# A change to a kernel

A Trainium2 kernel in raw Bass. Each change is traced through the code before it is run; then its result is given, and at the end why.

## The inputs

From the reference program:

~~~python
kernel_name = 'mk_recurrent_d1_jaxref_r4_983f5b'
_drawn_inputs = setup_inputs
def setup_inputs(seed: int=0):
    np.random.seed(seed)
    _w = jnp.asarray
    def _L0_attn_setup():
        import jax, jax.numpy as jnp
        import numpy as np
        N_HEADS = 16
        WINDOW = 128
        EPS = 1e-06
        NEG_INF = -1e+30
        def _l2norm(t):
            n = jnp.sqrt(jnp.sum(t * t, axis=-1, keepdims=True))
            return t / jnp.maximum(n, EPS)
        key = jax.random.key(seed)
        ks = jax.random.split(key, 5)
        B, T, D = (2, 512, 256)
        scale = 1.0 / np.sqrt(D)
        return {'x': jax.random.normal(ks[0], (B, T, D), dtype=jnp.float32), 'Wq': jax.random.normal(ks[1], (D, D), dtype=jnp.float32) * scale, 'Wk': jax.random.normal(ks[2], (D, D), dtype=jnp.float32) * scale, 'Wv': jax.random.normal(ks[3], (D, D), dtype=jnp.float32) * scale, 'Wo': jax.random.normal(ks[4], (D, D), dtype=jnp.float32) * scale}
    _L0_attn_in = _L0_attn_setup()
    def _L0_ffn_setup():
        import jax, jax.numpy as jnp
        import numpy as np
        BLOCK = 16
        _GRID = jnp.array([0.0, 0.5, 1.0, 1.5, 2.0, 3.0, 4.0, 6.0], dtype=jnp.float32)
        _MID = jnp.array([0.25, 0.75, 1.25, 1.75, 2.5, 3.5, 5.0], dtype=jnp.float32)
        def fp4_quant_dequant(x):
            shape = x.shape
            xb = x.reshape(shape[:-1] + (shape[-1] // BLOCK, BLOCK))
            scale = jnp.max(jnp.abs(xb), axis=-1, keepdims=True) / 6.0
            scale = jnp.maximum(scale, jnp.float32(1e-12))
            xn = xb / scale
            idx = jnp.searchsorted(_MID, jnp.abs(xn))
            q = _GRID[idx] * jnp.sign(xn) * scale
            return q.reshape(shape)
        def fp4_linear(x, w):
            xq = fp4_quant_dequant(x)
            wq = fp4_quant_dequant(w)
            return jnp.einsum('bsk,nk->bsn', xq, wq)
        key = jax.random.key(seed)
        k1, k2, k3, k4 = jax.random.split(key, 4)
        H, I = (256, 704)
        x = jax.random.normal(k1, (4, 1024, H), dtype=jnp.float32)
        w_gate = jax.random.normal(k2, (I, H), dtype=jnp.float32) * 0.02
        w_up = jax.random.normal(k3, (I, H), dtype=jnp.float32) * 0.02
        w_down = jax.random.normal(k4, (H, I), dtype=jnp.float32) * 0.02
        return {'x': x, 'w_gate': w_gate, 'w_up': w_up, 'w_down': w_down}
    _L0_ffn_in = _L0_ffn_setup()
    _d = {'L0_attn_x': _L0_attn_in['x'], 'L0_attn_Wq': _L0_attn_in['Wq'], 'L0_attn_Wk': _L0_attn_in['Wk'], 'L0_attn_Wv': _L0_attn_in['Wv'], 'L0_attn_Wo': _L0_attn_in['Wo'], 'L0_ffn_w_gate': _L0_ffn_in['w_gate'], 'L0_ffn_w_up': _L0_ffn_in['w_up'], 'L0_ffn_w_down': _L0_ffn_in['w_down']}
    _x0 = _d['L0_attn_x']
    _d['L0_attn_x'] = jax.random.normal(jax.random.fold_in(jax.random.key(seed), 1), (2, 2048, 256), dtype=_x0.dtype)
    del _x0
    return _d
def setup_inputs(seed=0):
    import zlib
    import numpy as np
    out = dict(_drawn_inputs(seed))
    spreads = {}
    factors = {'L0_attn_Wq': 8.0,
     'L0_attn_Wk': 8.0,
     'L0_attn_Wv': 8.0,
     'L0_attn_Wo': 8.0,
     'L0_ffn_w_gate': 8.0,
     'L0_ffn_w_up': 8.0,
     'L0_ffn_w_down': 8.0}
    for name, (base, spread) in spreads.items():
        noise = np.random.default_rng([zlib.crc32(name.encode()), seed]).standard_normal(out[name].shape)
        drawn = base * np.exp(spread * noise) if base else spread * noise
        out[name] = jnp.asarray(drawn.astype(out[name].dtype))
    for name, factor in factors.items():
        out[name] = (out[name] * factor).astype(out[name].dtype)
    return out
~~~

## The kernel

This version passes the check below. Lines that stand in the diff are not repeated here, as marked.

~~~python
import math
from contextlib import ExitStack
import numpy as np
import concourse.bass as bass
from concourse import mybir
F32, F32R, F16, I32 = mybir.dt.float32, mybir.dt.float32r, mybir.dt.float16, mybir.dt.int32
ALU = mybir.AluOpType
ACT = mybir.ActivationFunctionType
AX = mybir.AxisListType.X
P = 128
BATCH, SEQ, D = 2, 2048, 256
HEADS, HD = 16, 16
FF = 704
QB = 16
TILES = BATCH * SEQ // P
TPB = SEQ // P
KT = D // P
FT = math.ceil(FF / P)
FP = FT * P
HALF = FF // 2
GU_ROWS = 2 * FF // P
LN_EPS, NORM_EPS, SCALE_MIN = 1e-5, 1e-6, 1e-12
STEP_BITS = 0x40800000
MAGIC_A, MAGIC_B = 1.5 * 2**21, 1.5 * 2**22
TIE = 1.0 + 2.0**-22
RSQRT_SEED = 1597463007.0
BIAS_CENTRE = 80
X_GROUP = 4
# ... lines 29 to 34 stand in the diff
        def sb(name, shape, dt=F32):
            return ctx.enter_context(nc.sbuf_tensor(name, shape, dt))
        def sem(name):
            return ctx.enter_context(nc.semaphore(name))
        x_all = sb("x_all", [P, X_RING, D])
        ident = sb("ident", [P, P])
        ident16 = sb("ident16", [P, P], F16)
        wproj = [sb(f"wproj_{p}", [P, KT, 4 * D], F32R) for p in ("hi", "lo")]
        wgu = [sb(f"wgu_{p}", [P, KT, 2 * FF], F32R) for p in ("hi", "lo")]
        wdn = [sb(f"wdn_{p}", [P, FT, D], F32R) for p in ("hi", "lo")]
        keyfac = sb("keyfac", [P, 2, HEADS])
        probs = [sb(f"probs{i}", [P, HEADS // GRP, GRP, 2, P]) for i in range(P_BUFS)]
        q_slots = sb("q_slots", [P, Q_SLOTS, HEADS // 2, P], F16)
        k_slots = sb("k_slots", [P, K_SLOTS, HEADS // 2, P], F16)
        vals = sb("vals", [P, V_SLOTS, 2, HEADS, 32])
        qk_stack = sb("qk_stack", [P, 2 * HEADS, 4, HD], F16)
        qk_sq = sb("qk_sq", [P, 2 * HEADS, HD])
        qk_unit = sb("qk_unit", [P, 2 * HEADS, HD])
        stats = sb("stats", [P, 6])
        moments = [sb(f"moments{i}", [P, 2]) for i in range(3)]
        NS = 2 * HEADS + 1
        ss = sb("ss", [P, NS])
        rsq = [sb(f"rsq{i}", [P, NS]) for i in range(2)]
        newton = sb("newton", [P, NS])
        rstd = sb("rstd", [P, 3])
        xn = [sb(f"xn{i}", [P, D]) for i in range(2)]
        xq = [sb(f"xq{i}", [P, D]) for i in range(2)]
        class Scratch:
            def __init__(self, tag, width):
                self.amax = sb(f"{tag}_amax", [P, width // QB])
                self.scale = sb(f"{tag}_scale", [P, width // QB])
                self.wide = sb(f"{tag}_wide", [P, width // QB])
                self.rscale = sb(f"{tag}_rscale", [P, width // QB])
                self.norm = sb(f"{tag}_norm", [P, width])
                self.magic = sb(f"{tag}_magic", [P, width])
        sx, sh = Scratch("sx", D), Scratch("sh", FF)
        xnT = [[sb(f"xnT{p}{i}", [P, KT, P], F32R) for p in ("hi", "lo")] for i in range(2)]
        xqT = [[sb(f"xqT{p}{i}", [P, KT, P], F32R) for p in ("hi", "lo")] for i in range(2)]
        gate = [sb(f"gate{i}", [P, HALF]) for i in range(2)]
        h_raw = [sb(f"h_raw{i}", [P, FF]) for i in range(2)]
        h_q = [sb(f"h_q{i}", [P, FP]) for i in range(2)]
        hT = [sb(f"hT_{p}", [P, FT, P], F32R) for p in ("hi", "lo")]
        ffn_gate = [sb(f"ffn_gate{i}", [P, D]) for i in range(3)]
        pv_t = sb("pv_t", [P, HEADS // 4, P])
        den = sb("den", [P, HEADS])
        att = sb("att", [P, D])
# ... lines 81 to 122 stand in the diff
        def blocks(ap):
# ... lines 124 to 144 stand in the diff
              [k("bits")], k("magic"))
            step(mul, lambda e: e.tensor_tensor(norm, norm, magic, ALU.add), [k("magic")], k("up"))
            step(mul, lambda e: e.tensor_tensor(norm, norm, magic, ALU.subtract), [k("up")], k("grid"))
            step(mul, lambda e: e.tensor_tensor(blocks(dst), blocks(norm), per_block(scale, n), ALU.mult),
# ... lines 149 to 163 stand in the diff
            for kt in range(kts):
                for i, j in terms:
                    first, last = n == 0, n == kts * 3 - 1
                    pe(lambda e, i=i, j=j, kt=kt, first=first, last=last:
# ... lines 168 to 189 stand in the diff
        xg = lambda i: (x_all[:, i * X_GROUP % X_RING:i * X_GROUP % X_RING + X_GROUP, :],
                        x_d[i * X_GROUP * P:(i + 1) * X_GROUP * P, :].rearrange("(t p) d -> p t d", p=P))
        load("x0", *xg(0))
        load("ident", ident[:], ident_d)
# ... lines 194 to 210 stand in the diff
        load("wd", stage_dn.rearrange("p (r f) -> p r f", f=FF), wd_d.rearrange("(r p) f -> p r f", p=P))
# ... lines 212 to 297 stand in the diff
            own, prev = j % Q_SLOTS, (j - 1) % Q_SLOTS
# ... lines 299 to 350 stand in the diff
                            start=part == 0, stop=part == 1 or last),
# ... lines 352 to 493 stand in the diff
            @block.vector
            def _(e): emit("dve", e)
            @block.scalar
            def _(e): emit("act", e)
            @block.gpsimd
            def _(e): emit("pool", e)
            @block.sync
            def _(e):
                emit("sync", e)
                for i in range(Y_BUFS):
                    e.wait_ge(s_store[i], 16 * len(range(i, TILES, Y_BUFS)))
def kernel(L0_attn_x, L0_attn_Wq, L0_attn_Wk, L0_attn_Wv, L0_attn_Wo, L0_ffn_w_gate, L0_ffn_w_up, L0_ffn_w_down):
    import concourse.bacc as bacc
    from concourse.bass_utils import run_bass_kernel_spmd
    slopes = 2.0 ** (-8.0 * np.linspace(0.0, 1.0, HEADS))
    offset = np.arange(P)[:, None, None] + P * np.arange(2)[None, :, None] - BIAS_CENTRE
    arrays = {
        "x": np.ascontiguousarray(L0_attn_x).reshape(BATCH * SEQ, D),
        "wproj": np.ascontiguousarray(np.concatenate(
            [np.asarray(w).T for w in (L0_attn_Wq, L0_attn_Wk, L0_attn_Wv, L0_attn_Wo)], axis=1)),
        "wg": np.ascontiguousarray(L0_ffn_w_gate),
        "wu": np.ascontiguousarray(L0_ffn_w_up),
        "wd": np.ascontiguousarray(L0_ffn_w_down),
        "key_factors": np.exp(-slopes * offset).astype(np.float32),
        "identity": np.eye(P, dtype=np.float32),
    }
    nc = bacc.Bacc("TRN2", target_bir_lowering=False, num_devices=1)
    aps = [nc.dram_tensor(n, v.shape, mybir.dt.from_np(v.dtype), kind="ExternalInput").ap() for n, v in arrays.items()]
    out = nc.dram_tensor("out", (BATCH * SEQ, D), F32, kind="ExternalOutput").ap()
    build(nc, *aps, out)
    r = run_bass_kernel_spmd(nc, [arrays], core_ids=[0])
    return r.results[0]["out"].reshape(BATCH, SEQ, D)
~~~

## The check

Each version is built for the chip and then run in the instruction-level simulator with its race detector on. The run must end, and the outputs must be finite and agree with the reference within bounds. A version can fail by a data race, a semaphore race, a deadlock, NaN or inf, wrong values, a read of memory that it has not written, or a refusal by the build. The simulator fills memory that was never written with NaN and refuses most reads of bytes that still belong to an earlier tile.

## Change 1, to the kernel above

~~~diff
--- before.py
+++ after.py
@@ -29,6 +29,7 @@
 X_RING = 16
 P_BUFS, Q_SLOTS, K_SLOTS, V_SLOTS, Y_BUFS, X_LOADS = 3, 4, 2, 4, 3, TILES // X_GROUP
 GRP = 4
+BANKS = 6
 def build(nc, x_d, wproj_d, wg_d, wu_d, wd_d, keyfac_d, ident_d, out_d):
     ctx = ExitStack()
     with ctx:
@@ -81,42 +82,50 @@
         attT = [sb(f"attT_{p}", [P, KT, P], F32R) for p in ("hi", "lo")]
         y = [sb(f"y{i}", [P, D]) for i in range(Y_BUFS)]
         stage = [b[:].rearrange("p a b c d -> p (a b c d)") for b in probs]
-        sc = [ctx.enter_context(nc.psum_tensor(f"scores{i}", [P, 2, 2, 2, P], F32)) for i in range(2)]
-        bank = [ctx.enter_context(nc.psum_tensor(f"bank{i}", [P, 512], F32)) for i in range(4)]
+        sc = ctx.enter_context(nc.psum_tensor("scores", [P, 2, 2, 2, P], F32))
+        bank = [ctx.enter_context(nc.psum_tensor(f"bank{i}", [P, 512], F32)) for i in range(BANKS)]
         ENG = {"pe": nc.tensor, "dve": nc.vector, "act": nc.scalar, "pool": nc.gpsimd}
         esem = {e: sem(f"s_{e}") for e in ENG}
         s_load = {n: sem(f"s_load_{n}") for n in
                   ["wproj", "wg", "wu", "wd", "keyfac", "ident", *[f"x{i}" for i in range(X_LOADS)]]}
         s_store = [sem(f"s_store{i}") for i in range(Y_BUFS)]
+        at = {("load", n): (s, 16) for n, s in s_load.items()}
         steps = {e: [] for e in [*ENG, "sync"]}
-        count = {e: 0 for e in ENG}
-        at = {}
-        for n, s in s_load.items():
-            at[("load", n)] = (s, 16)
+        fresh = {e: [] for e in ENG}
         def step(eng, fn, waits=(), name=None):
-            inc = None
-            if name is not None:
-                if eng != "sync":
-                    count[eng] += 1
-                    at[name] = (esem[eng], count[eng])
-                    inc = (esem[eng], 1)
-            steps[eng].append((fn, list(waits), inc))
+            fresh[eng].append((fn, [w for w in waits if w is not None], name))
+        def settle(order=None):
+            for eng, queued in fresh.items():
+                groups, group = {}, []
+                for s in queued:
+                    group.append(s)
+                    if s[2] is not None:
+                        assert s[2][0] not in groups or not order
+                        groups.setdefault(s[2][0], []).extend(group)
+                        if not (order and eng in order):
+                            steps[eng] += group
+                        group = []
+                assert not group
+                if order and eng in order:
+                    for label in order[eng].split():
+                        steps[eng] += groups.pop(label, [])
+                    assert not groups, (eng, list(groups))
+                queued.clear()
         def emit(eng, engine):
-            for fn, waits, inc in steps[eng]:
+            for fn, waits, name in steps[eng]:
                 for w in waits:
-                    if w is not None:
-                        engine.wait_ge(*at[w])
+                    engine.wait_ge(*at[w])
                 ins = fn(engine)
-                if inc:
-                    ins.then_inc(*inc)
+                if eng in ENG and name is not None:
+                    ins.then_inc(esem[eng], 1)
         def v(fn, waits=(), name=None): step("dve", fn, waits, name)
         def a(fn, waits=(), name=None): step("act", fn, waits, name)
         def g(fn, waits=(), name=None): step("pool", fn, waits, name)
         def pe(fn, waits=(), name=None): step("pe", fn, waits, name)
-        bank_reader = [None] * 4
+        bank_reader = [None] * BANKS
         turn = [0]
         def take(last_reader):
-            b = turn[0] % 4
+            b = turn[0] % BANKS
             turn[0] += 1
             free, bank_reader[b] = bank_reader[b], last_reader
             return bank[b], free
@@ -124,21 +133,20 @@
             return ap.rearrange("p (n b) -> p n b", b=QB)
         def per_block(ap, n):
             return ap.rearrange("p (n o) -> p n o", o=1).to_broadcast([P, n, QB])
-        def quantise(tag, src, dst, s, width, src_ready, dst_free, mul, fill=()):
+        def quantise(tag, t, src, dst, s, src_ready, dst_free, mul):
+            width = src.shape[1]
             n = width // QB
             amax, scale, wide, rscale = (z[:, 0:n] for z in (s.amax, s.scale, s.wide, s.rscale))
             norm, magic = s.norm[:, 0:width], s.magic[:, 0:width]
-            k = lambda w: (w, *tag)
+            k = lambda w: (f"{w}.{tag}", t)
             v(lambda e: e.tensor_reduce(amax, blocks(src), AX, ALU.max, apply_absolute_value=True),
-              [src_ready, dst_free if dst is src else None, s.free], k("amax"))
+              [src_ready, s.free], k("amax"))
             v(lambda e: e.tensor_scalar(scale, amax, 1.0 / 6.0, SCALE_MIN, ALU.mult, ALU.max),
               [k("amax")], k("scale"))
             v(lambda e: e.tensor_scalar(wide, scale, TIE, None, ALU.mult), [k("scale")], k("wide"))
             v(lambda e: e.reciprocal(rscale, wide), [k("wide")], k("rscale"))
             step(mul, lambda e: e.tensor_tensor(blocks(norm), blocks(src), per_block(rscale, n), ALU.mult),
                  [k("rscale")], k("norm"))
-            for f in fill:
-                f()
             v(lambda e: e.tensor_scalar(magic.bitcast(I32), norm.bitcast(I32), STEP_BITS, None,
                                         ALU.bitwise_and), [k("norm")], k("bits"))
             a(lambda e: e.activation(magic, magic, ACT.Copy, bias=MAGIC_B, scale=MAGIC_A),
@@ -149,15 +157,16 @@
                  [k("grid"), dst_free], k("q"))
             s.free = k("q")
         sx.free = sh.free = None
-        def transpose_split(tag, srcs, hi, lo, src_ready, dst_free, cols):
-            b, free = take(("lo", *tag))
+        def transpose_split(tag, t, srcs, hi, lo, src_ready, dst_free):
+            cols = P * len(srcs)
+            b, free = take((f"lo.{tag}", t))
             for j, s in enumerate(srcs):
-                last = j == len(srcs) - 1
                 pe(lambda e, j=j, s=s: e.transpose(b[:, j * P:(j + 1) * P], s, ident[:]),
-                   [*src_ready, ("load", "ident"), free] if j == 0 else (), ("tr", *tag) if last else None)
-            a(lambda e: e.activation(hi, b[:, 0:cols], ACT.Copy), [("tr", *tag), dst_free], ("hi", *tag))
+                   [*src_ready, ("load", "ident"), free] if j == 0 else (),
+                   (f"tr.{tag}", t) if j == len(srcs) - 1 else None)
+            a(lambda e: e.activation(hi, b[:, 0:cols], ACT.Copy), [(f"tr.{tag}", t), dst_free], (f"hi.{tag}", t))
             v(lambda e: e.tensor_tensor(lo, b[:, 0:cols], hi.bitcast(F32), ALU.subtract),
-              [("hi", *tag), dst_free], ("lo", *tag))
+              [(f"hi.{tag}", t)], (f"lo.{tag}", t))
         def product(out, lhs, rhs, lo, hi, kts, waits, name, free):
             terms = [(0, 0), (0, 1), (1, 0)]
             n = 0
@@ -168,22 +177,24 @@
                        e.matmul(out, lhs[i][:, kt, :], rhs[j][:, kt, lo:hi], start=first, stop=last),
                        [*waits, free] if first else (), name if last else None)
                     n += 1
-        def rsqrt(tag, src, n, ready):
-            k = lambda w: (w, *tag)
-            r0, r1, t = rsq[0][:, 0:n], rsq[1][:, 0:n], newton[:, 0:n]
+        def rsqrt(tag, t, src, n, ready):
+            k = lambda w: (f"{w}.{tag}", t)
+            r0, r1, tmp = rsq[0][:, 0:n], rsq[1][:, 0:n], newton[:, 0:n]
             v(lambda e: e.tensor_scalar(r0.bitcast(I32), src.bitcast(I32), -0.5, RSQRT_SEED,
                                         ALU.mult, ALU.add), ready, k("seed"))
             cur, other, prev = r0, r1, k("seed")
             for i in range(3):
-                v(lambda e, c=cur: e.tensor_tensor(t, c, c, ALU.mult), [prev], k(f"sq{i}"))
-                v(lambda e: e.scalar_tensor_tensor(t, t, -0.5, src, ALU.mult, ALU.mult),
+                v(lambda e, c=cur: e.tensor_tensor(tmp, c, c, ALU.mult), [prev], k(f"sq{i}"))
+                v(lambda e: e.scalar_tensor_tensor(tmp, tmp, -0.5, src, ALU.mult, ALU.mult),
                   [k(f"sq{i}")], k(f"hx{i}"))
-                v(lambda e, c=cur, o=other: e.scalar_tensor_tensor(o, t, 1.5, c, ALU.add, ALU.mult),
+                v(lambda e, c=cur, o=other: e.scalar_tensor_tensor(o, tmp, 1.5, c, ALU.add, ALU.mult),
                   [k(f"hx{i}")], k(f"it{i}"))
                 cur, other, prev = other, cur, k(f"it{i}")
             return cur, prev
+        def sync(fn, waits=()):
+            steps["sync"].append((fn, list(waits), None))
         def load(name, dst, src, waits=()):
-            steps["sync"].append((lambda e: e.dma_start(dst, src).then_inc(s_load[name], 16), list(waits), None))
+            sync(lambda e: e.dma_start(dst, src).then_inc(s_load[name], 16), waits)
         stage_raw = stage[0][:, 0:GU_ROWS * D]
         stage_dn = stage[2][:, 0:2 * FF]
         stage_proj = stage[2][:, 2 * FF:2 * FF + KT * 4 * D]
@@ -194,17 +205,10 @@
         half_rows = FF // P
         rest = FF - half_rows * P
         raw_t = stage_raw.rearrange("p (r d) -> p r d", d=D)
-        steps["sync"].append((lambda e: e.dma_start(
-            raw_t[:, 0:half_rows, :], wg_d[0:half_rows * P, :].rearrange("(r p) d -> p r d", p=P)
-            ).then_inc(s_load["wg"], 16), [], None))
-        steps["sync"].append((lambda e: e.dma_start(
-            raw_t[0:rest, half_rows, :], wg_d[half_rows * P:FF, :]).then_inc(s_load["wg"], 16), [], None))
-        steps["sync"].append((lambda e: e.dma_start(
-            raw_t[rest:P, half_rows, :], wu_d[0:P - rest, :]).then_inc(s_load["wu"], 16), [], None))
-        steps["sync"].append((lambda e: e.dma_start(
-            raw_t[:, half_rows + 1:GU_ROWS, :],
-            wu_d[P - rest:FF, :].rearrange("(r p) d -> p r d", p=P)
-            ).then_inc(s_load["wu"], 16), [], None))
+        load("wg", raw_t[:, 0:half_rows, :], wg_d[0:half_rows * P, :].rearrange("(r p) d -> p r d", p=P))
+        load("wg", raw_t[0:rest, half_rows, :], wg_d[half_rows * P:FF, :])
+        load("wu", raw_t[rest:P, half_rows, :], wu_d[0:P - rest, :])
+        load("wu", raw_t[:, half_rows + 1:GU_ROWS, :], wu_d[P - rest:FF, :].rearrange("(r p) d -> p r d", p=P))
         at[("load", "wg")] = (s_load["wg"], 32)
         at[("load", "wu")] = (s_load["wu"], 32)
         load("wproj", stage_proj.rearrange("p (k n) -> p k n", k=KT), wproj_d.rearrange("(k p) n -> p k n", p=P))
@@ -212,86 +216,84 @@
         load("keyfac", keyfac[:], keyfac_d)
         for i in range(1, X_RING // X_GROUP):
             load(f"x{i}", *xg(i))
-        g(lambda e: e.memset(qk_stack[:, :, 3, :], 0.0), (), ("pad_stack",))
-        g(lambda e: e.memset(vals[:, :, :, :, HD:32], 0.0), (), ("pad_vals",))
+        g(lambda e: e.memset(qk_stack[:, :, 3, :], 0.0), (), ("pad_stack", 0))
+        g(lambda e: e.memset(vals[:, :, :, :, HD:32], 0.0), (), ("pad_vals", 0))
         for i in range(2):
             g(lambda e, i=i: e.memset(h_q[i][:, FF:FP], 0.0), (), ("pad_h", i))
-        v(lambda e: e.tensor_copy(ident16[:], ident[:]), [("load", "ident")], ("ident16",))
+            g(lambda e, i=i: e.memset(wdn[i][:, FT - 1, :].bitcast(F32), 0.0), (), ("pad_wdn", i))
+        v(lambda e: e.tensor_copy(ident16[:], ident[:]), [("load", "ident")], ("ident16", 0))
         for s in range(V_SLOTS):
             v(lambda e, s=s: e.tensor_copy(vals[:, s, :, :, HD], keyfac[:]),
-              [("pad_vals",), ("load", "keyfac")], ("ones", s))
+              [("pad_vals", 0), ("load", "keyfac")], ("ones", s))
+        def since(t, name):
+            return (name, t) if 0 <= t < TILES else None
+        flat = lambda z: z[:].rearrange("p k n -> p (k n)")
+        per_head = lambda z, n: z.rearrange("p (h o) -> p h o", o=1).to_broadcast([P, n, HD])
         def ln_stats(t):
-            v(lambda e: e.bn_stats(stats[:], x_all[:, t % X_RING, :]), [("load", f"x{t // X_GROUP}"), ("moments", t - 1) if t else None],
-              ("stats", t))
-            v(lambda e: e.bn_aggr(moments[t % 3][:], stats[:]), [("stats", t)], ("moments", t))
-        def ln_var(t):
-            v(lambda e: e.tensor_scalar(ss[:, 2 * HEADS:NS], moments[t % 3][:, 1:2], LN_EPS, None, ALU.add),
+            m = moments[t % 3]
+            v(lambda e: e.bn_stats(stats[:], x_all[:, t % X_RING, :]),
+              [("load", f"x{t // X_GROUP}"), since(t - 1, "moments")], ("stats", t))
+            v(lambda e: e.bn_aggr(m[:], stats[:]), [("stats", t)], ("moments", t))
+            v(lambda e: e.tensor_scalar(ss[:, 2 * HEADS:NS], m[:, 1:2], LN_EPS, None, ALU.add),
               [("moments", t)], ("var", t))
+        def keep_rstd(t, r, ready):
+            v(lambda e: e.tensor_copy(rstd[:, t % 3:t % 3 + 1], r), [ready], ("rstd", t))
         def x_norm(t):
             m = moments[t % 3]
-            v(lambda e: e.tensor_scalar(xn[t % 2][:], x_all[:, t % X_RING, :], m[:, 0:1], rstd[:, t % 3:t % 3 + 1],
-                                        ALU.subtract, ALU.mult),
-              [("rstd", t), ("tr", "xn", t - 2) if t > 1 else None], ("xn", t))
-            quantise(("x", t), xn[t % 2][:], xq[t % 2][:], sx, D, ("xn", t),
-                     ("tr", "xq", t - 2) if t > 1 else None, "dve")
+            v(lambda e: e.tensor_scalar(xn[t % 2][:], x_all[:, t % X_RING, :], m[:, 0:1],
+                                        rstd[:, t % 3:t % 3 + 1], ALU.subtract, ALU.mult),
+              [("rstd", t), since(t - 2, "tr.xn")], ("xn", t))
+            quantise("x", t, xn[t % 2][:], xq[t % 2][:], sx, ("xn", t), since(t - 2, "tr.xq"), "dve")
         def x_transposes(t):
-            flat = lambda z: z[:].rearrange("p k n -> p (k n)")
-            gone = t > 1
-            transpose_split(("xn", t), [xn[t % 2][:, k * P:(k + 1) * P] for k in range(KT)],
-                            *map(flat, xnT[t % 2]), [("xn", t)], ("v_mm", t - 2) if gone else None, D)
-            transpose_split(("xq", t), [xq[t % 2][:, k * P:(k + 1) * P] for k in range(KT)],
-                            *map(flat, xqT[t % 2]), [("q", "x", t)], ("up_mm", t - 2, 1) if gone else None, D)
+            transpose_split("xn", t, [xn[t % 2][:, k * P:(k + 1) * P] for k in range(KT)],
+                            *map(flat, xnT[t % 2]), [("xn", t)], since(t - 2, "v_mm"))
+            transpose_split("xq", t, [xq[t % 2][:, k * P:(k + 1) * P] for k in range(KT)],
+                            *map(flat, xqT[t % 2]), [("q.x", t)], since(t - 2, "up_mm1"))
         def projections(t):
             xT = xnT[t % 2]
             b, free = take(("unit", t))
-            product(b[:], xT, wproj, 0, 2 * D, KT, [("lo", "xn", t), ("wproj_lo",)], ("qk_mm", t), free)
+            product(b[:], xT, wproj, 0, 2 * D, KT, [("lo.xn", t), ("lo.wproj", KT - 1)], ("qk_mm", t), free)
             bv, free = take(("v_next", t))
             product(bv[:, 0:D], xT, wproj, 2 * D, 3 * D, KT, (), ("v_mm", t), free)
             qk = b[:].rearrange("p (h d) -> p h d", d=HD)
-            a(lambda e: e.activation(qk_sq[:], qk, ACT.Square),
-              [("qk_mm", t), ("ss", t - 1) if t else None], ("qk_sq", t))
+            a(lambda e: e.activation(qk_sq[:], qk, ACT.Square), [("qk_mm", t), since(t - 1, "ss")], ("qk_sq", t))
             v(lambda e: e.tensor_reduce(ss[:, 0:2 * HEADS], qk_sq[:], AX, ALU.add), [("qk_sq", t)], ("ss_raw", t))
             v(lambda e: e.tensor_scalar(ss[:, 0:2 * HEADS], ss[:, 0:2 * HEADS], NORM_EPS**2, None, ALU.max),
               [("ss_raw", t)], ("ss", t))
-            if t + 2 < TILES:
+            more = t + 2 < TILES
+            if more:
                 ln_stats(t + 2)
-                ln_var(t + 2)
-            n = NS if t + 2 < TILES else 2 * HEADS
-            r, done = rsqrt(("rs", t), ss[:, 0:n], n, [("ss", t), ("var", t + 2) if t + 2 < TILES else None])
-            if t + 2 < TILES:
-                c = (t + 2) % 3
-                v(lambda e: e.tensor_copy(rstd[:, c:c + 1], r[:, 2 * HEADS:NS]), [done], ("rstd", t + 2))
+            n = NS if more else 2 * HEADS
+            r, done = rsqrt("rs", t, ss[:, 0:n], n, [("ss", t), since(t + 2, "var")])
+            if more:
+                keep_rstd(t + 2, r[:, 2 * HEADS:NS], done)
             unit = qk_unit[:]
-            v(lambda e: e.tensor_tensor(unit, qk, r[:, 0:2 * HEADS].rearrange("p (h o) -> p h o", o=1)
-                                        .to_broadcast([P, 2 * HEADS, HD]), ALU.mult),
-              [done, ("hi_b", t - 1) if t else None], ("unit", t))
-            old = ("kT_mm", t - 1) if t else None
-            a(lambda e: e.activation(qk_stack[:, :, 0, :], unit, ACT.Copy), [("unit", t), old], ("hi_s", t))
-            v(lambda e: e.tensor_tensor(qk_stack[:, 0:HEADS, 2, :], unit[:, 0:HEADS, :],
-                                        qk_stack[:, 0:HEADS, 0, :], ALU.subtract), [("hi_s", t)], ("lo_q", t))
-            v(lambda e: e.tensor_tensor(qk_stack[:, HEADS:2 * HEADS, 1, :], unit[:, HEADS:2 * HEADS, :],
-                                        qk_stack[:, HEADS:2 * HEADS, 0, :], ALU.subtract), [("hi_s", t)], ("lo_k", t))
-            a(lambda e: e.activation(qk_stack[:, 0:HEADS, 1, :], unit[:, 0:HEADS, :], ACT.Copy), (), ("hi_a", t))
-            a(lambda e: e.activation(qk_stack[:, HEADS:2 * HEADS, 2, :], unit[:, HEADS:2 * HEADS, :], ACT.Copy),
-              (), ("hi_b", t))
+            v(lambda e: e.tensor_tensor(unit, qk, per_head(r[:, 0:2 * HEADS], 2 * HEADS), ALU.mult),
+              [done, since(t - 1, "hi_k2")], ("unit", t))
+            q_, k_ = slice(0, HEADS), slice(HEADS, 2 * HEADS)
+            hi = qk_stack[:, :, 0, :]
+            a(lambda e: e.activation(hi, unit, ACT.Copy), [("unit", t), since(t - 1, "kT_mm")], ("hi_qk", t))
+            v(lambda e: e.tensor_tensor(qk_stack[:, q_, 2, :], unit[:, q_], hi[:, q_], ALU.subtract),
+              [("hi_qk", t)], ("lo_q", t))
+            v(lambda e: e.tensor_tensor(qk_stack[:, k_, 1, :], unit[:, k_], hi[:, k_], ALU.subtract),
+              [("hi_qk", t)], ("lo_k", t))
+            a(lambda e: e.activation(qk_stack[:, q_, 1, :], unit[:, q_], ACT.Copy), (), ("hi_q2", t))
+            a(lambda e: e.activation(qk_stack[:, k_, 2, :], unit[:, k_], ACT.Copy), (), ("hi_k2", t))
             val = bv[:, 0:D].rearrange("p (h d) -> p h d", d=HD)
             for j, nm in enumerate(("v_own", "v_next")):
-                v(lambda e, j=j: e.tensor_tensor(
-                    vals[:, t % V_SLOTS, j, :, 0:HD], val, keyfac[:, j, :].rearrange("p (h o) -> p h o", o=1)
-                    .to_broadcast([P, HEADS, HD]), ALU.mult),
-                  [("v_mm", t), ("ones", t % V_SLOTS), ("pv", t - V_SLOTS) if t >= V_SLOTS else None], (nm, t))
+                v(lambda e, j=j: e.tensor_tensor(vals[:, t % V_SLOTS, j, :, 0:HD], val,
+                                                 per_head(keyfac[:, j, :], HEADS), ALU.mult),
+                  [("v_mm", t), ("ones", t % V_SLOTS), since(t - V_SLOTS, "pv")], (nm, t))
         def stack_transposes(t):
             for nm, h0, dst, waits, old in (
-                    ("qT", 0, q_slots[:, t % Q_SLOTS], [("lo_q", t), ("hi_a", t)],
-                     ("scores", t - Q_SLOTS + 1, 3) if t >= Q_SLOTS else None),
-                    ("kT", HEADS, k_slots[:, t % K_SLOTS], [("lo_k", t), ("hi_b", t)],
-                     ("scores", t - K_SLOTS, 3) if t >= K_SLOTS else None)):
+                    ("qT", 0, q_slots[:, t % Q_SLOTS], [("lo_q", t), ("hi_q2", t)], since(t - Q_SLOTS + 1, "scores3")),
+                    ("kT", HEADS, k_slots[:, t % K_SLOTS], [("lo_k", t), ("hi_k2", t)], since(t - K_SLOTS, "scores3"))):
                 b, free = take((nm, t))
                 b16 = b[:].bitcast(F16).rearrange("p (h n) -> p h n", n=P)
                 for pr in range(HEADS // 2):
                     src = qk_stack[:, h0 + 2 * pr:h0 + 2 * pr + 2, :, :].rearrange("p h s d -> p (h s d)")
                     pe(lambda e, pr=pr, src=src, b16=b16: e.transpose(b16[:, pr, :], src, ident16[:]),
-                       [*waits, ("pad_stack",), ("ident16",), free] if pr == 0 else (),
+                       [*waits, ("pad_stack", 0), ("ident16", 0), free] if pr == 0 else (),
                        (nm + "_mm", t) if pr == HEADS // 2 - 1 else None)
                 v(lambda e, dst=dst, b16=b16: e.tensor_copy(dst, b16), [(nm + "_mm", t), old], (nm, t))
         def halves(j):
@@ -299,52 +301,49 @@
             lo, hi = min(own, prev), max(own, prev)
             return (0 if own < prev else 1), slice(lo, hi + 1, hi - lo)
         def scores(j, grp):
-            s = sc[(j * (HEADS // GRP) + grp) % 2]
-            pb = probs[j % P_BUFS][:, grp].rearrange("p (b e) h q -> p b e h q", b=2)
             own, pair = halves(j)
             first = j % TPB == 0
-            older = ("exp", *divmod(j * 4 + grp - 2, 4)) if j * 4 + grp >= 2 else None
+            older = (f"exp{grp - 1}", j) if grp else since(j - 1, "exp3")
             for n in range(GRP):
                 e_, b_ = divmod(n, 2)
                 head = grp * GRP + n
                 r = slice(64 * b_, 64 * b_ + 3 * HD)
                 keys = k_slots[r, j % K_SLOTS, head // 2, :]
                 if first:
-                    out, qs = s[:, b_, e_, own, :], q_slots[r, j % Q_SLOTS, head // 2, :]
+                    out, qs = sc[:, b_, e_, own, :], q_slots[r, j % Q_SLOTS, head // 2, :]
                 else:
-                    out, qs = s[:, b_, e_], q_slots[r, pair, head // 2, :]
+                    out, qs = sc[:, b_, e_], q_slots[r, pair, head // 2, :]
                 pe(lambda e, out=out, keys=keys, qs=qs: e.matmul(out, keys, qs, start=True, stop=True),
-                   [("qT", j), ("kT", j), older] if n == 0 else (), ("scores", j, grp) if n == GRP - 1 else None)
+                   [("qT", j), ("kT", j), older] if n == 0 else (), (f"scores{grp}", j) if n == GRP - 1 else None)
             side = slice(own, own + 1) if first else slice(0, 2)
-            src = s[:, :, :, side, :].rearrange("p b e h q -> p (b e) h q")
+            src = sc[:, :, :, side, :].rearrange("p b e h q -> p (b e) h q")
             dst = probs[j % P_BUFS][:, grp, :, side, :]
-            used = ("pv", j - P_BUFS) if j >= P_BUFS else ("staged",)
-            a(lambda e: e.activation(dst, src, ACT.Exp), [("scores", j, grp), used], ("exp", j, grp))
+            a(lambda e: e.activation(dst, src, ACT.Exp),
+              [(f"scores{grp}", j), since(j - P_BUFS, "pv") or ("lo.wd4", 0)], (f"exp{grp}", j))
             own_p = probs[j % P_BUFS][:, grp, :, own, :]
             prev_p = probs[j % P_BUFS][:, grp, :, 1 - own, :]
             g(lambda e: e.affine_select(out=own_p, in_=own_p, compare_op=ALU.is_ge, fill=0.0, base=0,
                                         pattern=[[0, GRP], [-1, P]], channel_multiplier=1),
-              [("exp", j, grp)], ("mask_own", j, grp))
+              [(f"exp{grp}", j)], (f"mask_own{grp}", j))
             if not first:
                 g(lambda e: e.affine_select(out=prev_p, in_=prev_p, compare_op=ALU.is_gt, fill=0.0, base=0,
                                             pattern=[[0, GRP], [1, P]], channel_multiplier=-1),
-                  [("exp", j, grp)], ("mask_prev", j, grp))
+                  [(f"exp{grp}", j)], (f"mask_prev{grp}", j))
         def attend(i):
             last = i % TPB == TPB - 1
             b, free = take(("pv_t", i))
             own = halves(i)[0]
-            waits = [("v_own", i), ("mask_own", i, 3), free]
+            waits = [("v_own", i), ("mask_own3", i), free]
             if not last:
                 nxt = 1 - halves(i + 1)[0]
-                waits += [("v_next", i + 1), ("mask_prev", i + 1, 3)]
+                waits += [("v_next", i + 1), ("mask_prev3", i + 1)]
             for grp in range(4):
                 for part in range(1 if last else 2):
                     for n in range(GRP):
-                        head = grp * GRP + n
                         e_, b_ = divmod(n, 2)
                         t = i + part
                         pr = probs[t % P_BUFS][:, grp, b_ * 2 + e_, own if part == 0 else nxt, :]
-                        va = vals[:, t % V_SLOTS, part, head, :]
+                        va = vals[:, t % V_SLOTS, part, grp * GRP + n, :]
                         done = grp == 3 and n == GRP - 1 and (part == 1 or last)
                         pe(lambda e, n=n, grp=grp, pr=pr, va=va, part=part: e.matmul(
                             b[32 * n:32 * n + 32, grp * P:(grp + 1) * P], va, pr,
@@ -352,142 +351,159 @@
                            waits, ("pv", i) if done else None)
                         waits = ()
             v(lambda e: e.tensor_copy(pv_t[:].rearrange("p g q -> p (g q)"), b[:]),
-              [("pv", i), ("pv_back", i - 1) if i else None], ("pv_t", i))
-            bb, free = take(("att", i))
+              [("pv", i), since(i - 1, "pv_back")], ("pv_t", i))
+        def normalise(i):
+            b, free = take(("att", i))
             for grp in range(4):
-                pe(lambda e, grp=grp: e.transpose(bb[:, grp * P:(grp + 1) * P], pv_t[:, grp, :], ident[:]),
+                pe(lambda e, grp=grp: e.transpose(b[:, grp * P:(grp + 1) * P], pv_t[:, grp, :], ident[:]),
                    [("pv_t", i), free] if grp == 0 else (), ("pv_back", i) if grp == 3 else None)
-            o = bb[:].rearrange("p (h c) -> p h c", c=32)
+            o = b[:].rearrange("p (h c) -> p h c", c=32)
             v(lambda e: e.reciprocal(den[:], o[:, :, HD]), [("pv_back", i)], ("den", i))
             v(lambda e: e.tensor_tensor(att[:].rearrange("p (h d) -> p h d", d=HD), o[:, :, 0:HD],
-                                        den[:].rearrange("p (h o) -> p h o", o=1).to_broadcast([P, HEADS, HD]),
-                                        ALU.mult), [("den", i), ("tr", "att", i - 1) if i else None], ("att", i))
-        def attend_out(i):
-            transpose_split(("att", i), [att[:, k * P:(k + 1) * P] for k in range(KT)],
-                            *[z[:].rearrange("p k n -> p (k n)") for z in attT], [("att", i)],
-                            ("wo_mm", i - 1) if i else None, D)
+                                        per_head(den[:], HEADS), ALU.mult),
+              [("den", i), since(i - 1, "tr.att")], ("att", i))
+        def att_transposes(i):
+            transpose_split("att", i, [att[:, k * P:(k + 1) * P] for k in range(KT)],
+                            *map(flat, attT), [("att", i)], since(i - 1, "wo_mm"))
+        def output(i):
             bo, free = take(("gated", i))
-            product(bo[:, 0:D], attT, wproj, 3 * D, 4 * D, KT, [("lo", "att", i)], ("wo_mm", i), free)
+            product(bo[:, 0:D], attT, wproj, 3 * D, 4 * D, KT, [("lo.att", i)], ("wo_mm", i), free)
             yb = y[i % Y_BUFS]
             v(lambda e: e.tensor_tensor(yb[:], bo[:, 0:D], ffn_gate[i % 3][:], ALU.mult),
-              [("wo_mm", i), ("ffn_gate", i), ("store", i - Y_BUFS) if i >= Y_BUFS else None], ("gated", i))
+              [("wo_mm", i), ("ffn_gate", i), since(i - Y_BUFS, "store")], ("gated", i))
             v(lambda e: e.tensor_tensor(yb[:], yb[:], x_all[:, i % X_RING, :], ALU.add), [("gated", i)], ("y", i))
             s = s_store[i % Y_BUFS]
             at[("store", i)] = (s, 16 * (i // Y_BUFS + 1))
-            steps["sync"].append((lambda e: e.dma_start(out_d[i * P:(i + 1) * P, :], yb[:]).then_inc(s, 16),
-                                  [("y", i)], None))
+            sync(lambda e: e.dma_start(out_d[i * P:(i + 1) * P, :], yb[:]).then_inc(s, 16), [("y", i)])
             nxt = i // X_GROUP + X_RING // X_GROUP
             if i % X_GROUP == X_GROUP - 1 and nxt < X_LOADS:
                 load(f"x{nxt}", *xg(nxt), [("y", i)])
         def gate_up(t, half):
             lo, hi = half * HALF, (half + 1) * HALF
-            bg, free = take(("silu", t, half))
-            product(bg[:, 0:HALF], xqT[t % 2], wgu, lo, hi, KT, [("lo", "xq", t), ("wgu_lo",)], ("gate_mm", t, half), free)
-            bu, free = take(("h", t, half))
-            product(bu[:, 0:HALF], xqT[t % 2], wgu, FF + lo, FF + hi, KT, (), ("up_mm", t, half), free)
-            old = ("h", t - 1, half) if t else None
-            a(lambda e: e.activation(gate[half][:], bg[:, 0:HALF], ACT.Silu), [("gate_mm", t, half), old],
-              ("silu", t, half))
+            bg, free = take((f"silu{half}", t))
+            product(bg[:, 0:HALF], xqT[t % 2], wgu, lo, hi, KT, [("lo.xq", t), ("lo.wgu18", 0)],
+                    (f"gate_mm{half}", t), free)
+            bu, free = take((f"h{half}", t))
+            product(bu[:, 0:HALF], xqT[t % 2], wgu, FF + lo, FF + hi, KT, (), (f"up_mm{half}", t), free)
+            a(lambda e: e.activation(gate[half][:], bg[:, 0:HALF], ACT.Silu),
+              [(f"gate_mm{half}", t), since(t - 1, f"h{half}")], (f"silu{half}", t))
             v(lambda e: e.tensor_tensor(h_raw[t % 2][:, lo:hi], bu[:, 0:HALF], gate[half][:], ALU.mult),
-              [("silu", t, half), ("up_mm", t, half), ("norm", "h", t - 2) if t > 1 else None], ("h", t, half))
-        def h_quantise(t, fill=()):
-            quantise(("h", t), h_raw[t % 2][:], h_q[t % 2][:, 0:FF], sh, FF, ("h", t, 1),
-                     ("tr", "h", t - 2, 1) if t > 1 else ("pad_h", t % 2), "pool", fill)
+              [(f"silu{half}", t), (f"up_mm{half}", t), since(t - 2, "norm.h")], (f"h{half}", t))
+        def h_quantise(t):
+            quantise("h", t, h_raw[t % 2][:], h_q[t % 2][:, 0:FF], sh, ("h1", t), since(t - 2, "tr.h1"), "pool")
+        def h_transposes(t):
+            for part, (k0, k1) in enumerate(((0, 4), (4, FT))):
+                transpose_split(f"h{part}", t, [h_q[t % 2][:, k * P:(k + 1) * P] for k in range(k0, k1)],
+                                *[z[:, k0:k1, :].rearrange("p k n -> p (k n)") for z in hT],
+                                [("q.h", t), ("pad_h", t % 2)], since(t - 1, "down_mm"))
         def down(t):
-            for part, (k0, k1) in enumerate(((0, 4), (4, FT))):
-                transpose_split(("h", t, part), [h_q[t % 2][:, k * P:(k + 1) * P] for k in range(k0, k1)],
-                                *[z[:, k0:k1, :].rearrange("p k n -> p (k n)") for z in hT], [("q", "h", t), ("pad_h", t % 2)],
-                                ("down_mm", t - 1) if t else None, (k1 - k0) * P)
-        def down_mm(t):
-            b, free = take(("ffn_gate", t))
-            product(b[:, 0:D], hT, wdn, 0, D, FT, [("lo", "h", t, 1), ("wdn_lo",)], ("down_mm", t), free)
-            a(lambda e: e.activation(ffn_gate[t % 3][:], b[:, 0:D], ACT.Silu),
-              [("down_mm", t), ("gated", t - 3) if t >= 3 else None], ("ffn_gate", t))
+            b, free = take(("down", t))
+            product(b[:, 0:D], hT, wdn, 0, D, FT, [("lo.h1", t), ("lo.wd4", 0)], ("down_mm", t), free)
+            fg = ffn_gate[t % 3][:]
+            a(lambda e: e.activation(fg, b[:, 0:D], ACT.Copy), [("down_mm", t), since(t - 3, "gated")], ("down", t))
+        def down_silu(t):
+            fg = ffn_gate[t % 3][:]
+            a(lambda e: e.activation(fg, fg, ACT.Silu), [("down", t)], ("ffn_gate", t))
         for t in (0, 1):
             ln_stats(t)
-            ln_var(t)
-            r, done = rsqrt(("ln", t), ss[:, 2 * HEADS:NS], 1, [("var", t)])
-            v(lambda e, r=r, t=t: e.tensor_copy(rstd[:, t:t + 1], r), [done], ("rstd", t))
-        class Stage:
-            pass
+            r, done = rsqrt("ln", t, ss[:, 2 * HEADS:NS], 1, [("var", t)])
+            keep_rstd(t, r, done)
+        x_norm(0)
+        class Staging:
+            free = None
+        wst = Staging()
         n_gu, n_dn = GU_ROWS * D, 2 * FF
-        wst = Stage()
         small = stage[1][:, n_gu:n_gu + 4 * (n_gu // QB)].rearrange("p (a n) -> p a n", a=4)
         wst.amax, wst.scale, wst.wide, wst.rscale = (small[:, i, :] for i in range(4))
-        wst.free = None
         magic_rows = (stage[0].shape[1] - n_gu) // D
         wst.magic = stage[0][:, n_gu:n_gu + magic_rows * D]
         lots = [(r, min(r + magic_rows, GU_ROWS)) for r in range(0, GU_ROWS, magic_rows)]
         for i, (r0, r1) in enumerate(lots):
             wst.norm = stage[1][:, r0 * D:r1 * D]
-            quantise(("wgu", i), stage_raw[:, r0 * D:r1 * D], stage_raw[:, r0 * D:r1 * D], wst, (r1 - r0) * D,
-                     ("load", "wg") if r1 * P <= FF else ("load", "wu"), None, "dve")
-        wq_t = stage_raw.rearrange("p (r d) -> p r d", d=D)
+            raw = stage_raw[:, r0 * D:r1 * D]
+            quantise("wgu", i, raw, raw, wst, ("load", "wg") if r1 * P <= FF else ("load", "wu"), None, "dve")
         for kt in range(KT):
             for r0 in range(0, GU_ROWS, 4):
                 r1 = min(r0 + 4, GU_ROWS)
-                transpose_split(("wgu", kt, r0), [wq_t[:, r, kt * P:(kt + 1) * P] for r in range(r0, r1)],
-                                *[z[:, kt, r0 * P:r1 * P] for z in wgu], [("q", "wgu", len(lots) - 1)],
-                                None, (r1 - r0) * P)
-        at_wgu = ("lo", "wgu", KT - 1, 8)
+                transpose_split(f"wgu{kt}{r0}", 0, [raw_t[:, r, kt * P:(kt + 1) * P] for r in range(r0, r1)],
+                                *[z[:, kt, r0 * P:r1 * P] for z in wgu], [("q.wgu", len(lots) - 1)], None)
         for kt in range(KT):
-            sp = stage_proj.rearrange("p (k n) -> p k n", k=KT)[:, kt, :]
-            a(lambda e, kt=kt, sp=sp: e.activation(wproj[0][:, kt, :], sp, ACT.Copy), [("load", "wproj")], ("wproj_hi", kt))
-            v(lambda e, kt=kt, sp=sp: e.tensor_tensor(wproj[1][:, kt, :], sp, wproj[0][:, kt, :].bitcast(F32), ALU.subtract),
-              [("wproj_hi", kt)], ("wproj_lo",))
+            raw = stage_proj.rearrange("p (k n) -> p k n", k=KT)[:, kt, :]
+            a(lambda e, kt=kt, raw=raw: e.activation(wproj[0][:, kt, :], raw, ACT.Copy), [("load", "wproj")], ("hi.wproj", kt))
+            v(lambda e, kt=kt, raw=raw: e.tensor_tensor(wproj[1][:, kt, :], raw, wproj[0][:, kt, :].bitcast(F32),
+                                                       ALU.subtract), [("hi.wproj", kt)], ("lo.wproj", kt))
         wst.norm, wst.magic = stage[1][:, 0:n_dn], stage[1][:, n_dn:2 * n_dn]
-        quantise(("wd", 0), stage_dn, stage_dn, wst, n_dn, ("load", "wd"), None, "dve")
+        quantise("wd", 0, stage_dn, stage_dn, wst, ("load", "wd"), None, "dve")
         dq_t = stage_dn.rearrange("p (r f) -> p r f", f=FF)
-        for i in range(2):
-            g(lambda e, i=i: e.memset(wdn[i][:, FT - 1, :].bitcast(F32), 0.0), (), ("pad_wdn", i))
         for k0 in range(0, FT, 2):
-            b, free = take(("lo", "wd", k0))
+            b, free = take((f"lo.wd{k0}", 0))
             for j, (k, r) in enumerate(((k, r) for k in (k0, k0 + 1) for r in range(2))):
                 w = min(P, FF - k * P)
-                pe(lambda e, j=j, k=k, r=r, w=w, b=b: e.transpose(b[0:w, j * P:(j + 1) * P], dq_t[:, r, k * P:k * P + w], ident[:]),
-                   [("q", "wd", 0), free] if j == 0 else (), ("tr", "wd", k0) if j == 3 else None)
+                pe(lambda e, j=j, k=k, r=r, w=w, b=b: e.transpose(
+                    b[0:w, j * P:(j + 1) * P], dq_t[:, r, k * P:k * P + w], ident[:]),
+                   [("q.wd", 0), free] if j == 0 else (), (f"tr.wd{k0}", 0) if j == 3 else None)
             part = lambda k: (min(P, FF - k * P), slice((k - k0) * D, (k - k0 + 1) * D))
-            for k in range(k0, k0 + 2):
+            for k in (k0, k0 + 1):
                 w, c = part(k)
                 a(lambda e, k=k, w=w, c=c, b=b: e.activation(wdn[0][0:w, k, :], b[0:w, c], ACT.Copy),
-                  [("tr", "wd", k0), ("pad_wdn", 1)], ("hi", "wd", k))
-            for k in range(k0, k0 + 2):
+                  [(f"tr.wd{k0}", 0), ("pad_wdn", 1)], (f"hi.wd{k}", 0))
+            for k in (k0, k0 + 1):
                 w, c = part(k)
-                v(lambda e, k=k, w=w, c=c, b=b: e.tensor_tensor(wdn[1][0:w, k, :], b[0:w, c],
-                                                               wdn[0][0:w, k, :].bitcast(F32), ALU.subtract),
-                  [("hi", "wd", k0 + 1)], ("lo", "wd", k0))
-        at[("wgu_lo",)] = at[at_wgu]
-        at[("wdn_lo",)] = at[("lo", "wd", FT - 2)]
-        at[("staged",)] = at[("lo", "wd", FT - 2)]
-        x_norm(0)
+                v(lambda e, k=k, w=w, c=c, b=b: e.tensor_tensor(
+                    wdn[1][0:w, k, :], b[0:w, c], wdn[0][0:w, k, :].bitcast(F32), ALU.subtract),
+                  [(f"hi.wd{k0 + 1}", 0)], (f"lo.wd{k0 + k % 2 - 1}" if k == k0 else f"lo.wd{k0}", 0))
+        x_transposes(0)
+        settle()
+        ORDER = {
+            "dve": """xn amax.x scale.x wide.x rscale.x norm.x bits.x
+                      ss_raw ss stats moments var v_own seed.rs v_next sq0.rs up.x hx0.rs grid.x
+                      it0.rs q.x sq1.rs hx1.rs it1.rs sq2.rs hx2.rs it2.rs unit rstd
+                      h0 lo_q lo_k h1 lo.h0 lo.h1 amax.h scale.h wide.h rscale.h
+                      pv_t lo.xn lo.xq den att bits.h
+                      qT kT lo.att gated y""",
+            "act": """exp3 qk_sq exp0 magic.x silu0 silu1 ffn_gate
+                      hi.h0 hi.h1 hi_qk exp1 hi_q2 hi_k2 hi.xn hi.xq exp2 magic.h hi.att down""",
+            "pool": """mask_own3 mask_prev3 mask_own0 mask_prev0
+                       mask_own1 mask_prev1 norm.h mask_own2 mask_prev2 up.h grid.h q.h""",
+        }
         for t in range(TILES + 3):
-            now, att_t, out_t = t < TILES, 0 <= t - 1 < TILES, 0 <= t - 3 < TILES
-            if now:
-                x_transposes(t)
-            if att_t:
+            if t < TILES:
+                projections(t)
+            if 0 <= t - 1 < TILES:
                 scores(t - 1, 0)
-            if now:
-                projections(t)
-            if att_t:
+            if t < TILES:
+                gate_up(t, 0)
+                gate_up(t, 1)
+                h_quantise(t)
+            if 0 <= t - 1 < TILES:
                 scores(t - 1, 1)
-            if now:
-                gate_up(t, 0)
-            if att_t:
-                scores(t - 1, 2)
-            if now:
-                gate_up(t, 1)
-                h_quantise(t, [lambda: x_norm(t + 1)] if t + 1 < TILES else ())
-            if att_t:
-                scores(t - 1, 3)
-            if out_t:
+                h_transposes(t - 1)
+            if 0 <= t - 3:
                 attend(t - 3)
-            if now:
-                stack_transposes(t)
-            if out_t:
-                attend_out(t - 3)
+            if t + 1 < TILES:
+                x_norm(t + 1)
+                x_transposes(t + 1)
+            if 0 <= t - 3:
+                normalise(t - 3)
             if 0 <= t - 1 < TILES:
                 down(t - 1)
-                down_mm(t - 1)
+                scores(t - 1, 2)
+            if 0 <= t - 2 < TILES:
+                down_silu(t - 2)
+            if t < TILES:
+                stack_transposes(t)
+            if 0 <= t - 1 < TILES:
+                scores(t - 1, 3)
+            if 0 <= t - 3:
+                att_transposes(t - 3)
+                output(t - 3)
+            settle(ORDER)
+        for eng in ENG:
+            n = 0
+            for _, _, name in steps[eng]:
+                if name is not None:
+                    n += 1
+                    at[name] = (esem[eng], n)
         with nc.Block() as block:
             @block.tensor
             def _(e): emit("pe", e)
~~~

### Trace

1. Hunks in the diff's order.
 - `BANKS = 6`; `sc` becomes one tensor `[P,2,2,2,P]`; `bank` goes from 4 to 6.
 - `step` queues into `fresh`; `settle(order)` appends to `steps`, regrouped by label; `emit` increments `esem[eng]` for each named step; `at` is filled after the loop.
 - `take` rotates over 6 banks.
 - `quantise`, `transpose_split` and `rsqrt` use names `(label, t)`; the `fill` argument and the wait on `dst_free` at `lo` go; `quantise` also drops it at `amax`.
 - Gate and up loads go through `load`; the `pad_wdn` memsets move earlier.
 - `since(t, name)` replaces the conditional waits; `ln_var` merges into `ln_stats`; `keep_rstd` is added.
 - `projections`, `stack_transposes`, `scores`, `attend`, `normalise`, `att_transposes`, `output`, `gate_up`, `h_transposes`, `down` and `down_silu` are renamed or split.
 - Weight staging is renamed; `x_norm(0)` and `x_transposes(0)` come before the loop.
 - `ORDER` fixes the issue order on dve, act and pool; the loop body is rearranged; PE keeps code order.

2. PSUM space. `sc` holds 2*2*2*128 fp32 = 4096 bytes per partition, two banks. Six banks of 512 fp32 make 12288 bytes. The sum is 16384 bytes, the 8 banks of 2 KiB that the Trainium skill's page on PSUM gives. It fits exactly.

3. Do the assertions in `settle` fire? Each list ends with a named step: the last transpose, the last matmul of a `product`, the last matmul with `n == GRP - 1` in `scores`, and `done` in `attend`. So `assert not group` holds. Act labels made in an iteration are exp0-3, qk_sq, magic.x, silu0, silu1, ffn_gate, hi.h0, hi.h1, hi_qk, hi_q2, hi_k2, hi.xn, hi.xq, magic.h, hi.att and down; all stand in `ORDER["act"]`. Pool has the four own and four prev masks plus norm.h, up.h, grid.h and q.h, all listed. Dve has the x chain, the rs chain, h0, h1, v_own, v_next, the h chain, lo.*, pv_t, den, att, qT, kT, gated and y, all listed. Missing labels pop an empty list, so edge iterations build.

4. Are the new weight names real? KT = 2, GU_ROWS = 11 and r0 runs 0, 4, 8, so the last tag is `wgu18` and `lo.wgu18` exists. FT = 6 gives k0 = 0, 2, 4. The second `lo` of each pair is `lo.wd0`, `lo.wd2`, `lo.wd4`; the first is `lo.wd-1`, `lo.wd1`, `lo.wd3`. `("lo.wd4", 0)` is therefore the last dve write of the staging. `lo.wproj` with KT-1 = 1 is the second of the two. These close.

5. Semaphore values. `n` counts named steps over the final `steps[eng]`, and `emit` increments once for each of those same steps. Value and position agree after the reordering. Increments ride on the engine instruction, so they signal completion.

6. Does the dropped `dst_free` at `lo` open a race on `xnT`? The `hi` step on act waits on `dst_free`, and `lo` waits on `hi`. The order passes through act and holds.

7. Data along the dve list. `seed.rs` waits for `ss` and `var`, both earlier. `it2.rs` writes `rsq[1]`; `unit` and `rstd` read it, and the next `it0.rs` comes an iteration later behind its own chain. `xn` for t+1 needs `rstd` for t+1, made in iteration t-1 (or before the loop for tile 1). `moments[(t+2)%3]` was last read by `xn` of tile t-1 in iteration t-2, below the count awaited by `stats`. `h_q` columns FF:FP are covered by `pad_h` at the transposes, while q.h writes only 0:FF. No break appears.

8. First trip, t = 0. PE: `projections(0)`, `gate_up(0,0)`, `gate_up(0,1)`, `x_transposes(1)`, `stack_transposes(0)`. No scores are queued, so act starts at `qk_sq`, then magic.x, silu0, silu1, hi_qk, and on. Dve gives `xn` to `bits.x`, then `ss_raw`. `v_own` waits for `v_mm`, early on PE. `lo.xn` waits for `hi.xn`, whose PE transposes wait for `xn`, and `lo.xq` waits for `hi.xq`, whose PE transposes wait for q.x, both already ahead in dve's list. `qT` and `kT` come after `lo_q` and `lo_k`. This trip completes.

9. Trip t = 1. The body queues `scores(0, 0)`, `scores(0, 1)`, `scores(0, 2)` and `scores(0, 3)`, all before the one `settle(ORDER)`. Does any exp stand ahead of one it depends on? `ORDER["act"]` begins "exp3 qk_sq exp0", then "exp1", then "exp2". The group labelled exp3 in this settle is `("exp3", 0)`, since `scores(t - 1, 3)` has j = 0. Act's first instruction of the trip is thus `exp3` of tile 0.

10. Its waits are `[(f"scores{grp}", j), ...]`, here `("scores3", 0)`, the last matmul of `scores(0, 3)`. On PE the order is `projections(1)`, scores0, `gate_up`, scores1, and later scores2 and scores3. The single `sc` gives `older = (f"exp{grp - 1}", j) if grp`, so scores1 of tile 0 waits for `("exp0", 0)`. That exp stands behind `exp3` on act, and act's queue is strict FIFO by the Trainium skill's page on PSUM. PE's matmuls start in program order too.

11. Is there a way out through counting? `at[("exp0", 0)]` has a value above `at[("exp3", 0)]` on `s_act`, as exp3 and qk_sq are counted before it. Act's semaphore cannot reach it while exp3 is held. PE does not reach scores3 while scores1 is held. The cycle is exp3 → scores3 → scores1 → exp0 → exp3.

12. Could exp3 belong to an older tile, the only way that list could work? The loop has no call with `t - 2` for scores; `scores(t - 1, 3)` is the only one with group 3. A middle trip, t = 10, would repeat the cycle with j = 9, and the last, t = 32, with j = 31. The pool list starts with `mask_own3` too, which waits on the same exp3, so pool stalls as well.

13. Does something fail earlier on the way to t = 1? The staging writes the weight buffers before `projections(0)` and `gate_up(0, 0)` read them; `pad_wdn` on pool precedes the `hi.wd` waits on it. Banks rotate with each last reader's name, and the readers `unit`, `v_next`, `silu0`, `h0` and `lo.*` are all made. Nothing fires first.

14. Weighing: buffers, banks, names and counts hold. The act order against the PE order at t = 1 stops on every schedule. The forecast is that the run hangs, with no output row stored.

Verdict before the run: it deadlocks (chance of passing: 3 in 100).

### Result

The version deadlocked.

~~~text
DeadlockException: Deadlock detected!
simulate(): machine quiescent with 27 timeline(s) still parked — deadlock:
  core 0 I-10631: parked on SemWait { wait: SyncWait { sync_type: semaphore, id: 100, ant_name: Some("s_pe"), wait_mode: sem_ge_imm, wait_value: Some(38), wait_reg: None }, receive_overhead_ns: 4 }
  core 0 I-12209: parked on SemWait { wait: SyncWait { sync_type: semaphore, id: 102, ant_name: Some("s_act"), wait_mode: sem_ge_imm, wait_value: Some(32), wait_reg: None }, receive_overhead_ns: 35 }
  core 0 I-12997: parked on SemWait { wait: SyncWait { sync_type: semaphore, id: 101, ant_name: Some("s_dve"), wait_mode: sem_ge_imm, wait_value: Some(275), wait_reg: None }, receive_overhead_ns: 0 }
[cut]
~~~

## Trying a fix

Steps 9 to 12 found this: `s_pe` 38 recounts to `("scores3", 0)`, awaited by `exp3`, and `s_act` 32 to `("exp3", 0)`, awaited by pool's `mask_own3`. The message is cut. The repair must supply tile t-2's group 3 ahead of the projections, matching both ORDER lists.

~~~diff
--- before.py
+++ after.py
@@ -468,4 +468,6 @@
         }
         for t in range(TILES + 3):
+            if 0 <= t - 2 < TILES:
+                scores(t - 2, 3)
             if t < TILES:
                 projections(t)
@@ -493,6 +495,4 @@
             if t < TILES:
                 stack_transposes(t)
-            if 0 <= t - 1 < TILES:
-                scores(t - 1, 3)
             if 0 <= t - 3:
                 att_transposes(t - 3)
~~~

`scores3` of tile t-2 now needs only `exp2` and slots from the trip before, so `exp3` can lead act and the masks can lead pool. `attend(t - 3)` still finds `mask_prev3` of t-2, and `kT` of t still waits for `scores3` of t-2. Tile 31's scores finish at t = 33, inside the range. Bank turns and PSUM space stay the same. The remaining risk is a second cycle or race first exposed in the steady trips; tracing the lists shows none. Chance of passing: 91 in 100.

The patched version passed the check.

The pass confirms that the cycle is gone and that no second one, race or wrong value shows in the simulator; the patched version was not run on a chip. It cures the fault and keeps both ORDER lists. It gives up issuing group 3 of a tile in the same trip as groups 0 to 2. Moving `exp3` behind `exp2`, and its masks behind `mask_prev2`, is another place (not run). The forecast's "slots from the trip before" is off: `kT` of t-2 is from trip t-2. Its "must supply tile t-2's group 3 ahead of the projections" is too strict: by the code, behind `projections(t)` and ahead of `scores(t - 1, 0)` would also do (not run).

## Why change 1 failed

An in-order queue must not hold, ahead of an entry, another one whose producer waits for that entry, itself or through work ahead of it in its own queue. The rule comes from the code, with the Trainium skill's PSUM page stating strict FIFO for ScalarE and program order for matmuls. Before the change `step` appended each engine's work in code order, so exp0 stood ahead of exp3 of its tile. A chip would hang as well (not run).

The trace in hindsight. The forecast before the run was right, by the right cause. Steps 9 to 11 decided it, and they hold. Step 13 left the bank waits of t = 1 untraced. Recounted, `gate_up(1, 0)` and `gate_up(1, 1)` free on `lo.xn`, `lo.xq`, `qT` and `kT` from t = 0, so PE does reach scores1. The first-trip walk of step 8 is borne out. The failing run did not test the buffer checks of steps 6 and 7 past t = 1. The patched version ran all the trips with those lines unchanged and passed, which agrees with them.

To carry over. When a change fixes an engine's issue order by label, work out which tile each label names in that settle. Then follow each label's waits through the producer's in-order queue, the first label's first, to see whether one needs a later entry of the same list.
